# A change to a kernel

A Trainium2 kernel in raw Bass. Each change is traced through the code before it is run; then its result is given, and at the end why.

## The inputs

The reference program's inputs, by name, type and shape:

~~~text
L0_attn_x: float32 [16, 256, 128]
L0_attn_w_qkv: float32 [384, 128]
L0_attn_b_qkv: float32 [384]
L0_attn_w_proj: float32 [128, 128]
L0_attn_b_proj: float32 [128]
L0_attn_pos_independent: float32 [32, 2]
L0_ffn_Wqkv: float32 [6, 128, 3072]
L0_ffn_q_scale: float32 [6, 64]
L0_ffn_k_scale: float32 [6, 64]
L0_ffn_Wo: float32 [6, 1024, 128]
L0_ffn_ln_g: float32 [6, 128]
L0_ffn_ln_b: float32 [6, 128]
L0_ffn_W1: float32 [6, 128, 682]
L0_ffn_b1: float32 [6, 682]
L0_ffn_W2: float32 [6, 341, 128]
L0_ffn_b2: float32 [6, 128]
~~~

## The kernel

This version passes the check below. Parts that the changes do not touch are left out, as marked.

~~~python
from contextlib import ExitStack
import concourse.bass as bass
import numpy as np
from concourse import mybir
F32 = mybir.dt.float32
BF16 = mybir.dt.bfloat16
F32R = mybir.dt.float32r
ALU = mybir.AluOpType
ACT = mybir.ActivationFunctionType
AX = mybir.AxisListType.X
P = 128
B, T, D = 16, 256, 128
TQ = T // P
H = 16
HD0 = D // H
STRIP = 32
HPC0 = P // STRIP
NC0 = H // HPC0
NP0 = H // 2
VW0 = STRIP + HD0
HD = 64
HPC = P // HD
NCH = H // HPC
L = 6
WIN = 32
FI = 341
FC = 3
KB = P + WIN
SPAN = P + KB
S0W = 3 * P
EPS = 1e-5
MASKED = -1e30
BIG = 3.0e38
NORM_MAX = 1e12
SWAP = [(r + 16) % 32 for r in range(32)]
ORDER = [16 * a + r if r < 16 else HD // 2 + 16 * a + r - 16 for a in range(2) for r in range(32)]
C_ID, C_CAUSAL, C_LOCAL, C_COS, C_SIN, C_BLK, C_CEN, C_ONE, C_POS = 0, 128, 512, 800, 1312, 1824, 1952, 2080, 2081
C_N = C_POS + 4 * P
A_Q, A_K, A_V, A_P, A_N = 0, 512, 1024, 1152, 1280
V_BQ, V_BK, V_BV, V_BP, V_POS, V_N = 0, 4, 8, 9, 10, 11
WCH = 2 * P
W_V = NCH * WCH
W_SC = W_V + NCH * P
WA_N = W_SC + 4
VH = NCH * P // 2
VSTEP = (0, 3, 4, 7)
B1_AT = 2 * P + 16
F_O = 0
F_1 = F_O + NCH * P
F_G = F_1 + 2 * FC * P
F_B = F_G + 1
# ... lines 52 to 54 left out
WF_N = F_B2 + 1
def sequence_kernel(nc, x, consts, toeplitz, hope_w, hope_v, attn_w, ffn_w, out):
    with ExitStack() as ctx:
        def sb(name, shape, dt=F32):
            return ctx.enter_context(nc.sbuf_tensor(name, shape, dt))
        def sem(name):
            return ctx.enter_context(nc.semaphore(name))
        stream = sb("stream", [P, B * T])
        skip = sb("skip", [P, B * T])
        cst = sb("cst", [P, C_N])
# ... lines 65 to 71 left out
        blkr = sb("blkr", [P, P], F32R)
# ... lines 73 to 78 left out
        def sb0(name, shape, dt=F32):
            return first.enter_context(nc.sbuf_tensor(name, shape, dt))
# ... lines 81 to 104 left out
        sq = sb("sq", [P, 2, T])
        sqh = sb("sqh", [P, 2, T], F32R)
        sqr = sb("sqr", [P, 2, T], F32R)
# ... lines 108 to 130 left out
        def bank(name):
            return ctx.enter_context(nc.psum_tensor(name, [P, 512], F32))
        def pair(name):
            return ctx.enter_context(nc.psum_tensor(name, [P, 2, 512], F32))
        OO, FF = bank("OO"), bank("FF")
        SS, QY, TN = pair("SS"), pair("QY"), pair("TN")
        S0, S1 = SS[:, 0, :], SS[:, 1, :]
        QK, YY = QY[:, 0, :], QY[:, 1, :]
        TT, NV = TN[:, 0, :], TN[:, 1, :]
# ... lines 140 to 155 left out
        n_done = sem("n_done")
# ... lines 157 to 180 left out
        kr_ready = sem("kr_ready")
        rq_ready = sem("rq_ready")
# ... lines 183 to 186 left out
        sqr_ready = sem("sqr_ready")
# ... lines 188 to 239 left out
        FIRST = 1
        block = ctx.enter_context(nc.Block())
        def slot(t, n):
            return t[:, bass.ds(n * T, T)]
        def attention0(eng, prepare, body, finish):
            prepare()
            body(0, False, False, True)
            body(1, True, False, True)
            with eng.Fori(2, B - 1) as b:
                body(b, True, True, True)
            body(B - 1, True, True, False)
            finish()
        def present(p, lag, k0, k1):
            return k0 if p >= lag else k1
        def pipeline(eng, step):
            def sequence(l, s, par, k1=True, k2=True, k3=True, role=None, more=True):
                if role == "first":
                    at = (0, B - 1, B - 2, B - 3, 1)
# ... lines 258 to 267 left out
            def middle(l):
                for s in range(3, B - 1):
                    sequence(l, s, s % 2)
# ... lines 271 to 281 left out
            for p in range(NCH):
                step(L - 1, L * B, (None, B - 1, B - 2, B - 3, None), p, False, True, True, True, None, 0)
            for p in range(NCH):
                step(L - 1, L * B + 1, (None, None, B - 1, B - 2, None), p, False, False, True, True, None, 1)
            for p in range(NCH - 1):
                step(L - 1, L * B + 2, (None, None, None, B - 1, None), p, False, False, False, True, None, 0)
        @block.sync
        def _(sp):
            def load_x(g):
                w = B // 4
                return sp.dma_start(stream[:, g * w * T:(g + 1) * w * T].rearrange("p (b t) -> p b t", t=T),
                                    x[g * w:(g + 1) * w].rearrange("b p t -> p b t"))
            load_x(0).then_inc(x0_in, 16)
            sp.dma_start(hv[:, :], hope_v).then_inc(hope_in, 16)
            sp.dma_start(hw[:, :], hope_w).then_inc(hope_in, 16)
            sp.dma_start(cst[:, :], consts).then_inc(consts_in, 16)
            sp.dma_start(toep[:, :], toeplitz).then_inc(toep_in, 16)
            for g in range(1, 4):
# ... lines 300 to 325 left out
        def _(pe):
            mm = nc.tensor.matmul
            for own in (pos_done, c0_done, var_done, q0_done, k0_done, v0_done, s0_done, t0_done, pv0_done,
                        y0_done, qk_done, v_done, s_done, n_done, pv_done, t_done, y_done,
                        cen_done, fvar_done, b1_done, w1_done, w2_done):
                pe.sem_inc(own, FIRST)
            def centre(src):
                mm(FF[:, 0:T], cen, src, start=True, stop=True).then_inc(c0_done, 1)
            def variance(e):
                pe.wait_ge(dsq_ready, e + 1 + FIRST)
                mm(FF[:, T:2 * T], mean_w[:, :], dsq[:, :], start=True, stop=True).then_inc(var_done, 1)
            def project(at, r, own):
                for i in range(2):
                    c = 2 * r + i
                    last = mm(FF[:, i * T:(i + 1) * T], hw[:, at + c * P:at + (c + 1) * P], xn[:, :],
                              start=True, stop=True)
                last.then_inc(own, 1)
            def prepare():
# ... lines 344 to 349 left out
                for c in range(NC0):
                    last = mm(OO[:, c:c + 1], cst[0:64, C_POS + c * P:C_POS + (c + 1) * P],
                              hv[0:64, V_POS:V_POS + 1], start=True, stop=True)
                last.then_inc(pos_done, 1)
# ... lines 354 to 358 left out
            def body(b, prev, far, nxt):
                for j in range(NP0):
                    G = b * NP0 + j
# ... lines 362 to 377 left out
                    if nxt and j == 3:
                        if not prev:
                            pe.wait_ge(x_in, 48)
                        pe.wait_ge(v0_ready, b + 1 + FIRST)
                        centre(slot(stream, b + 1))
                    if prev and j == 7:
                        pe.wait_ge(x1_ready, b + FIRST)
                        centre(slot(skip, b - 1))
                    if prev or j >= 2:
                        transposes0(G, j % 2, prev or j >= 3)
                    if prev or j >= 3:
                        values0(b, j)
                    if j == 2:
                        pe.wait_ge(k0_ready, 2 * b + 2 + FIRST)
                        for t in range(TQ):
                            last = mm(FF[:, t * P:(t + 1) * P], xn[:, t * P:(t + 1) * P], hw[:, A_V:A_V + P],
                                      start=True, stop=True)
# ... lines 395 to 400 left out
            def scores0(b, j, prev):
                G = b * NP0 + j
                sx = (SS, QY)[j % 2]
                c = j // 2
                if j in (0, 4):
                    pe.wait_ge(q0_ready, 2 * b + j // 4 + 1 + FIRST)
                    pe.wait_ge(k0_ready, 2 * b + j // 4 + 1 + FIRST)
                if prev or j >= 2:
                    pe.wait_ge(p0_ready, G - 1 + FIRST)
                if not prev:
                    pe.wait_ge(bias0_ready, j + 1 + FIRST)
                    pe.wait_ge(casts_ready, 3 + FIRST)
                ts = slice(j * S0W, (j + 1) * S0W)
                mm(sx[:, 0, 0:S0W], identr[:, :], tr[:, ts], start=True, stop=False)
                mm(sx[:, 0, 0:S0W], identr[:, :], th[:, ts], start=False, stop=False)
                mm(sx[:, 1, 0:S0W], identb[:, :], causalb[:, :], start=True, stop=False)
                for t, (lo, hi) in enumerate(((0, P), (P, S0W))):
                    for i in range(2):
                        f = STRIP * (2 * i + j % 2)
                        last = mm(sx[:, i, lo:hi], qh[f:f + STRIP, c, t * P:(t + 1) * P], kh[f:f + STRIP, c, 0:hi - lo],
                                  start=False, stop=(t == TQ - 1))
                last.then_inc(s0_done, 1)
            def transposes0(G, par, old):
                pe.wait_ge(sc0_ready, G - 1 + FIRST)
                if old:
                    pe.wait_ge(pt0_ready, G - 2 + FIRST)
                for i in range(2):
                    for k in range(3):
                        last = nc.tensor.transpose(TN[:, i, k * P:(k + 1) * P], pp0[:, par, i, k * P:(k + 1) * P], ident)
                last.then_inc(t0_done, 1)
            def values0(b, j):
# ... lines 432 to 436 left out
                par, hh = jj % 2, jj % HPC0
                for t in range(TQ):
                    for i in range(2):
                        ct = 2 * i + jj // HPC0
                        o = OO[ct * STRIP:(ct + 1) * STRIP, t * P:T]
                        w = v0[:, t, ct, hh * STRIP:(hh + 1) * STRIP]
                        m = pt0[:, par, i, 0:T] if t == 0 else pt0[:, par, i, T:S0W]
                        last = mm(o, w, m, start=(hh == 0 and t == 0), stop=(hh == HPC0 - 1 and t == TQ - 1),
                                  skip_group_check=True)
                last.then_inc(pv0_done, 1)
            def output(b, ks):
                pe.wait_ge(k0_ready, ks + FIRST)
                pe.wait_ge(aot0_ready, b + 1 + FIRST)
                mm(FF[:, 0:T], hw[:, A_P:A_P + P], aot0[:, :], start=True, stop=True).then_inc(y0_done, 1)
            def finish():
                variance(2 * B - 2)
                for j in range(3):
                    if j < 2:
                        transposes0(B * NP0 + j, j % 2, True)
                    values0(B, j)
                pe.wait_ge(ln_ready, 2 * B - 1 + FIRST)
                output(B - 1, 2 * B)
                pe.wait_ge(x1_ready, B + FIRST)
                centre(slot(skip, B - 1))
                variance(2 * B - 1)
            attention0(pe, prepare, body, finish)
            def turned(G, p, k0, k1):
                if present(p, 4, k0, k1):
                    pe.wait_ge(sc_ready, G - 3 + FIRST)
                    pe.wait_ge(pt_ready, G - 4 + FIRST)
                    for i in range(HPC):
                        for t in range(TQ):
                            k, at_key = TQ * i + t, KB * t
                            last = nc.tensor.transpose(TT[:, k * P:(k + 1) * P],
                                                       pp[:, p % 2, i, at_key:at_key + P], ident)
                    last.then_inc(t_done, 1)
            def step(l, n, at, p, k0, k1, k2, k3, role, odd):
                G = n * NCH + p
                if k0:
                    w, qk = p * WCH, QK
                    if role == "first":
                        pe.wait_ge(low_ready, l * NCH + p + 1 + FIRST)
                    if p == 0:
                        pe.wait_ge(xr_ready, 2 * n + 2 + FIRST)
                    pe.wait_ge(sqr_ready, G + FIRST)
                    for i in range(2):
                        c = w + i * P
                        o = qk[:, i * T:(i + 1) * T]
                        mm(o, wr[:, c:c + P], xh[:, odd, :], start=True, stop=False)
                        mm(o, wh[:, c:c + P], xr[:, odd, :], start=False, stop=False)
                        last = mm(o, wh[:, c:c + P], xh[:, odd, :], start=False, stop=True)
                    last.then_inc(qk_done, 1)
                behind = odd and k2 and p >= 5
                if not behind:
                    turned(G, p, k0, k1)
                if present(p, 2, k0, k1):
                    par = p % 2
                    pe.wait_ge(max_ready, G - 2 + FIRST)
                    pe.wait_ge(kr_ready, G - 1 + FIRST)
                    for i, sc in enumerate((S0, S1)):
                        f = HD * i
                        mm(sc[:, 0:P], qkr[f:f + HD, par, 0:P], kr[f:f + HD, par, 0:P], start=True, stop=True)
                    for i, sc in enumerate((S0, S1)):
                        f = HD * i
                        last = mm(sc[:, P:SPAN], qkr[f:f + HD, par, P:T], kr[f:f + HD, par, P - WIN:T],
                                  start=True, stop=True)
                    last.then_inc(s_done, 1)
                if present(p, 1, k0, k1):
                    par = (p - 1) % 2
                    pe.wait_ge(sqr_ready, G + FIRST)
                    if p >= 2 or not (k0 and not k1):
                        pe.wait_ge(kr_ready, G - 1 + FIRST)
                        pe.wait_ge(rq_ready, G - 1 + FIRST)
                    if role == "second" and p == 7:
                        pe.wait_ge(b1_ready, l + 1 + FIRST)
                    mm(NV[:, 0:T], blkr[:, :], sqh[:, par, :], start=True, stop=False)
                    mm(NV[:, 0:T], blkr[:, :], sqr[:, par, :], start=False, stop=True)
                    for t in range(TQ):
                        last = mm(NV[:, T + 2 * t:T + 2 * t + 2], sq[:, par, t * P:(t + 1) * P],
                                  cst[:, C_BLK:C_BLK + P:HD], start=True, stop=True)
                    last.then_inc(n_done, 1)
                if behind:
                    turned(G, p, k0, k1)
                if k1 and p == 5:
                    pe.wait_ge(xs2_ready, n + FIRST)
                    if k2:
                        pe.wait_ge(fval_ready, (n - 1) * FC + FIRST)
                        pe.wait_ge(fgate_ready, (n - 1) * FC + FIRST)
                    if k0:
                        pe.wait_ge(v_ready, 4 * n + 3 + FIRST)
                    mm(FF[:, 0:T], cen, xs2[:, :], start=True, stop=True).then_inc(cen_done, 1)
                if k1 and p == 6:
                    pe.wait_ge(fdsq_ready, n + FIRST)
                    if k3:
                        pe.wait_ge(xnew_ready, n - 2 + FIRST)
                    mm(FF[:, T:2 * T], mean_w[:, :], dsq[:, :], start=True, stop=True).then_inc(fvar_done, 1)
                if k2 and 1 <= p < 3:
                    up(n - 2, p)
                if k0 and p in VSTEP:
                    g = VSTEP.index(p)
                    h, t = g // TQ, g % TQ
                    vb = FF if p in (3, 4) else YY
                    if role == "first":
                        pe.wait_ge(vlow_ready, l * 2 + h + 1 + FIRST)
                    if p == 3 and k2:
                        pe.wait_ge(fval_ready, (n - 1) * FC + FIRST)
                        pe.wait_ge(fgate_ready, (n - 1) * FC + FIRST)
                    if p == 7 and k1:
                        pe.wait_ge(xm_ready, n + FIRST)
                    pe.wait_ge(v_ready, 4 * n + g + FIRST)
                    ts, ws = slice(t * P, (t + 1) * P), slice(h * VH, (h + 1) * VH)
                    mm(vb[:, :], xh[:, odd, ts], wvr[:, ws], start=True, stop=False)
                    mm(vb[:, :], xr[:, odd, ts], wvh[:, ws], start=False, stop=False)
                    mm(vb[:, :], xh[:, odd, ts], wvh[:, ws], start=False, stop=True).then_inc(v_done, 1)
                if k1 and 1 <= p <= 4:
                    if p == 1 and role == "second":
# ... lines 553 to 556 left out
                    for c in (2 * p - 2, 2 * p - 1):
                        last = mm(YY[:, 0:T], wf[:, F_O + c * P:F_O + (c + 1) * P], aot[:, 1 - odd, c, :],
                                  start=(c == 0), stop=(c == NCH - 1))
                    if p == 4:
                        last.then_inc(y_done, 1)
                if k3 and p == 5:
                    if role is None or role == "last":
                        pe.wait_ge(w2_in, l * 16 + 16)
                    pe.wait_ge(fh_ready, n - 2 + FIRST)
                    pe.wait_ge(xnew_ready, n - 3 + FIRST)
                    if k2:
                        pe.wait_ge(fval_ready, (n - 1) * FC + FIRST)
                        pe.wait_ge(fgate_ready, (n - 1) * FC + FIRST)
                    for j in range(FC):
                        last = mm(FF[:, T:2 * T], wf[:, F_2 + j * P:F_2 + (j + 1) * P], fval[:, 1 - odd, j, :],
                                  start=(j == 0), stop=(j == FC - 1))
                    last.then_inc(w2_done, 1)
                if present(p, 4, k0, k1):
                    par, c = p % 2, (p - 4) % NCH
                    pe.wait_ge(pt_ready, G - 3 + FIRST)
                    pe.wait_ge(ptp_ready, G - 3 + FIRST)
                    pe.wait_ge(aot_ready, G - 4 + FIRST)
                    if p == 4:
                        pe.wait_ge(v_ready, 4 * n + 2 + FIRST)
                    if p == 0:
                        pe.wait_ge(v_ready, 4 * n + FIRST)
                    for i in range(HPC):
                        mm(OO[i * HD:(i + 1) * HD, 0:KB], vs[:, 0, c, i, :], pt[:, par, i, 0, :],
                           start=True, stop=False, skip_group_check=True)
                    for i in range(HPC):
                        last = mm(OO[i * HD:(i + 1) * HD, P:T], vs[:, 1, c, i, :], pt[:, par, i, 1, 0:P],
                                  start=False, stop=True, skip_group_check=True)
                    last.then_inc(pv_done, 1)
                if k2 and p == 0:
                    up(n - 2, 0)
                if role == "second" and p == 6:
                    pe.wait_ge(w1_in, l * 16 + 16)
                    pe.wait_ge(kr_ready, G + FIRST)
                    pe.wait_ge(rq_ready, G + FIRST)
                    for c in range(2 * FC):
                        last = mm(NV[:, B1_AT + c:B1_AT + c + 1], wf[:, F_1 + c * P:F_1 + (c + 1) * P],
                                  wf[:, F_B:F_B + 1], start=True, stop=True)
                    last.then_inc(b1_done, 1)
                if role == "second" and p == 7:
                    pe.wait_ge(w1r_ready, l + 1 + FIRST)
            def up(m, j):
                pe.wait_ge(nr_ready, m + 1 + FIRST)
                if j:
                    pe.wait_ge(fval_ready, m * FC + j + FIRST)
                for i in range(2):
                    c = (2 * j + i) * P
                    o = FF[:, i * T:(i + 1) * T]
                    mm(o, w1r[:, c:c + P], nh[:, :], start=True, stop=False)
                    mm(o, w1h[:, c:c + P], nr[:, :], start=False, stop=False)
                    last = mm(o, w1h[:, c:c + P], nh[:, :], start=False, stop=True)
                last.then_inc(w1_done, 1)
            pipeline(pe, step)
        @block.vector
        def _(dve):
            v = nc.vector
            for own in (setup_ready, casts_ready, hbias_ready, ln_ready, k0_ready, v0_ready,
                        max0_ready, pt0_ready, rec0_ready, aot0_ready, x1_ready, tables_ready, clear_ready, v_ready,
                        qkc_ready, qkx_ready, kr_ready, rq_ready, max_ready, ptp_ready, rec_ready, aot_ready,
                        sqr_ready, xm_ready, xs2_ready, fxn_ready, w1g_ready, b1_ready, fval_ready, xnew_ready, total_ready):
                dve.sem_inc(own, FIRST)
            def scale(dst, e):
                dve.wait_ge(rstd_ready, e + 1 + FIRST)
                v.tensor_tensor(dst, FF[:, 0:T], rstd[:, :], ALU.mult).then_inc(ln_ready, 1)
            v.memset(mean_w[:, :], 1.0 / D)
            v.memset(eps[:, :], EPS)
            v.memset(v0[:, :, :, :], 0.0)
            v.memset(xs2[:, :], 0.0).then_inc(setup_ready, 1)
            dve.wait_ge(setup_ready, 1 + FIRST)
            dve.wait_ge(consts_in, 16)
            v.tensor_copy(identb[:, :], ident).then_inc(casts_ready, 1)
            v.tensor_copy(causalb[:, :], cst[:, C_CAUSAL:C_CAUSAL + S0W]).then_inc(casts_ready, 1)
            v.tensor_copy(identr[:, :], ident).then_inc(casts_ready, 1)
            v.tensor_copy(blkr[:, :], blk)
            dve.wait_ge(hope_in, 32)
            v.tensor_scalar(hbias[:, 0:4], hv[:, V_BQ:V_BQ + 4], HD0 ** -0.5, cst[:, C_ONE:C_ONE + 1],
                            ALU.mult, ALU.add)
            scale(xn[:, :], 0)
# ... lines 639 to 641 left out
            def k_evac(b, r):
                dve.wait_ge(k0_done, 2 * b + r + 1 + FIRST)
                for i in range(2):
                    c = 2 * r + i
                    last = v.tensor_scalar(kh[:, c, :], FF[:, i * T:(i + 1) * T], hbias[:, 4 + c:5 + c], None, ALU.add)
                last.then_inc(k0_ready, 1)
            def prepare():
                k_evac(0, 0)
            def body(b, prev, far, nxt):
                for j in range(NP0):
                    G = b * NP0 + j
# ... lines 653 to 657 left out
                    if nxt and j == 4:
                        scale(xn[:, :], 2 * b if prev else 1)
                    if prev or j >= 1:
                        reciprocal(G, (j - 1) % 2, prev or j >= 3)
                    dve.wait_ge(s0_done, G + 1 + FIRST)
                    if prev or j >= 2:
                        dve.wait_ge(p0_ready, G - 1 + FIRST)
                    v.tensor_reduce(nmax0[:, j % 2, 0:2], sx[:, :, 0:P], AX, ALU.max, negate=True)
                    v.tensor_reduce(nmax0[:, j % 2, 2:4], sx[:, :, P:S0W], AX, ALU.max, negate=True)\
                        .then_inc(max0_ready, 1)
                    if prev or j >= 2:
                        pt_evac(G, j % 2, prev or j >= 4)
                    if j == 2:
                        if prev:
                            out_evac(b - 1)
                        dve.wait_ge(v0_done, b + 1 + FIRST)
                        v.tensor_copy(v0[:, :, :, :].rearrange("p t c (h w) -> p t c h w", w=VW0)[:, :, :, :, 0:HD0],
                                      FF[:, 0:T].rearrange("p (t c h e) -> p t c h e", t=TQ, c=NC0, h=HPC0))\
                            .then_inc(v0_ready, 1)
                    if nxt and j == 5:
# ... lines 678 to 680 left out
            def reciprocal(G, par, old):
                dve.wait_ge(p0_ready, G + FIRST)
                if old:
                    dve.wait_ge(sc0_ready, G - 2 + FIRST)
                v.reciprocal(rec0[:, par, :], psum0[:, par, :]).then_inc(rec0_ready, 1)
            def pt_evac(G, par, old):
                dve.wait_ge(t0_done, G - 1 + FIRST)
                if old:
                    dve.wait_ge(pv0_done, G - 3 + FIRST)
                v.tensor_copy(pt0[:, par, :, :], TN[:, :, 0:S0W]).then_inc(pt0_ready, 1)
            def out_evac(b):
                dve.wait_ge(pv0_done, (b + 1) * NP0 + FIRST)
                dve.wait_ge(y0_done, b + FIRST)
                v.tensor_scalar(aot0[:, :], OO[:, 0:T], hv[:, V_BV:V_BV + 1], None, ALU.add).then_inc(aot0_ready, 1)
            def add_x(b):
                dve.wait_ge(y0_done, b + 1 + FIRST)
                v.scalar_tensor_tensor(slot(skip, b), FF[:, 0:T], hv[:, V_BP:V_BP + 1], slot(stream, b),
                                       ALU.add, ALU.add).then_inc(x1_ready, 1)
            def finish():
                scale(slot(stream, B - 2), 2 * B - 2)
                reciprocal(B * NP0, 1, True)
                pt_evac(B * NP0, 0, True)
                pt_evac(B * NP0 + 1, 1, True)
                out_evac(B - 1)
                add_x(B - 1)
                scale(slot(stream, B - 1), 2 * B - 1)
            attention0(dve, prepare, body, finish)
            def step(l, n, at, p, k0, k1, k2, k3, role, odd):
                G = n * NCH + p
                if role == "first" and p == 0:
                    dve.wait_ge(qkc_ready, l * B * NCH + FIRST)
                    dve.wait_ge(wa_in, l * 16 + 16)
                    for i in range(2):
                        last = v.tensor_scalar(cosw[:, i * T:(i + 1) * T], cst[:, C_COS + i * T:C_COS + (i + 1) * T],
                                               wa[:, W_SC + 2 * i:W_SC + 2 * i + 1], None, ALU.mult)
                    last.then_inc(tables_ready, 1)
                    dve.wait_ge(tables_ready, l + 1 + FIRST)
                if k1 and p == 5 and not (odd and k2):
                    shifted(n, at)
                if present(p, 4, k0, k1):
                    dve.wait_ge(sc_ready, G - 3 + FIRST)
                    if present(p, 6, k0, k1):
                        dve.wait_ge(pv_done, G - 5 + FIRST)
                    v.transpose(pt[P - WIN:P, p % 2, :, 0, P:KB], pp[0:WIN, p % 2, :, P:KB]).then_inc(ptp_ready, 1)
                if k2 and 1 <= p <= 3:
                    value(n - 2, p - 1, odd, k3)
                if k3 and p == 6:
                    if role is None or role == "last":
                        dve.wait_ge(w2_in, l * 16 + 16)
                    dve.wait_ge(w2_done, n - 2 + FIRST)
                    dve.wait_ge(xm_ready, n - 2 + FIRST)
                    if k1:
                        dve.wait_ge(fdsq_ready, n + FIRST)
                    x = slot(stream, at[3])
                    v.scalar_tensor_tensor(x, FF[:, T:2 * T], wf[:, F_B2:F_B2 + 1], x, ALU.add, ALU.add)\
                        .then_inc(xnew_ready, 1)
                if k0:
                    dve.wait_ge(qk_done, G + 1 + FIRST)
                    if p >= 2 or k1:
                        dve.wait_ge(qkr_ready, G - 1 + FIRST)
                    qk = QK
                    v.tensor_tensor(qkc[:, p % 2, :], qk[:, :], cosw[:, :], ALU.mult).then_inc(qkc_ready, 1)
                    v.stream_shuffle(qkx[:, p % 2, :], qk[:, :], SWAP).then_inc(qkx_ready, 1)
                late = odd and k2 and p == 4
                if not late:
                    sums(G, p, k0, k1)
                if role == "second" and p == 7:
                    dve.wait_ge(b1_done, l + 1 + FIRST)
                    v.tensor_tensor(b1g[:, :], NV[:, B1_AT:B1_AT + 2 * FC], wf[:, F_B1:F_B1 + 2 * FC], ALU.add)\
                        .then_inc(b1_ready, 1)
                masked(G, p, k0, k1)
                if k0:
                    dve.wait_ge(sq_ready, G + 1 + FIRST)
                    v.tensor_tensor(sqr[:, p % 2, :], QK[:, T:2 * T], sqh[:, p % 2, :], ALU.subtract).then_inc(sqr_ready, 1)
                turn = odd and k2 and p == 3
                if not turn:
                    unit(G, p, k0, k1)
                if k1 and p == 7:
                    dve.wait_ge(frstd_ready, n + FIRST)
                    v.tensor_tensor(xn[:, :], FF[:, 0:T], rstd[:, :], ALU.mult).then_inc(fxn_ready, 1)
                if k1 and p == 6:
                    dve.wait_ge(xs2_ready, n + FIRST)
                    x = slot(stream, at[1])
                    v.tensor_tensor(x, YY[:, 0:T], x, ALU.add).then_inc(xm_ready, 1)
                if k0 and p in VSTEP:
                    g = VSTEP.index(p)
                    h, t = g // TQ, g % TQ
                    dve.wait_ge(v_done, 4 * n + g + 1 + FIRST)
                    if k1:
                        dve.wait_ge(pv_done, (n - 1) * NCH + 4 * (h + 1) + FIRST)
                    v.tensor_copy(vs[:, t, 4 * h:4 * (h + 1), :, :].rearrange("p c i e -> p (c i e)"), (FF if p in (3, 4) else YY)[:, :])\
                        .then_inc(v_ready, 1)
                if role == "second" and p == 5:
                    dve.wait_ge(w1_in, l * 16 + 16)
                    dve.wait_ge(w1r_ready, l + FIRST)
                    v.tensor_scalar(w1g[:, :], wf[:, F_1:F_G], wf[:, F_G:F_G + 1], None, ALU.mult)\
                        .then_inc(w1g_ready, 1)
                if present(p, 4, k0, k1):
                    c = (p - 4) % NCH
                    dve.wait_ge(pv_done, G - 3 + FIRST)
                    if c == 0 and k1:
                        dve.wait_ge(y_done, n - 1 + FIRST)
                    v.tensor_copy(aot[:, odd if p >= 4 else 1 - odd, c, :], OO[:, 0:T]).then_inc(aot_ready, 1)
                if turn:
                    unit(G, p, k0, k1)
                if late and k1:
                    shifted(n, at)
                if late:
                    sums(G, p, k0, k1)
            def shifted(n, at):
                dve.wait_ge(y_done, n + FIRST)
                x = slot(stream, at[1])
                v.tensor_tensor(xs2[0:HD, :], YY[0:HD, 0:T], x[0:HD, :], ALU.add)
                v.tensor_tensor(xs2[HD:P, 1:T], YY[HD:P, 0:T - 1], x[HD:P, 0:T - 1], ALU.add)\
                    .then_inc(xs2_ready, 1)
            def sums(G, p, k0, k1):
                if present(p, 3, k0, k1):
                    dve.wait_ge(p_ready, G - 2 + FIRST)
                    if present(p, 5, k0, k1):
                        dve.wait_ge(sc_ready, G - 4 + FIRST)
                    v.reciprocal(rec[:, (p - 3) % 2, :], psum[:, (p - 3) % 2, :]).then_inc(rec_ready, 1)
            def unit(G, p, k0, k1):
                if present(p, 1, k0, k1):
                    par = (p - 1) % 2
                    dve.wait_ge(rn_ready, G + FIRST)
                    dve.wait_ge(qkr_ready, G + FIRST)
                    if present(p, 3, k0, k1):
                        dve.wait_ge(s_done, G - 2 + FIRST)
                        dve.wait_ge(max_ready, G - 2 + FIRST)
                    v.scalar_tensor_tensor(kr[:, par, :], NV[:, 0:T], NORM_MAX, qkr[:, par, T:2 * T],
                                           ALU.min, ALU.mult).then_inc(kr_ready, 1)
                    v.tensor_scalar(rq[:, par, :], NV[:, T:T + 4], NORM_MAX, -1.0, ALU.min, ALU.mult).then_inc(rq_ready, 1)
            def masked(G, p, k0, k1):
                if present(p, 2, k0, k1):
                    par = p % 2
                    dve.wait_ge(consts_in, 16)
                    dve.wait_ge(s_done, G - 1 + FIRST)
                    dve.wait_ge(rq_ready, G - 1 + FIRST)
                    if present(p, 4, k0, k1):
                        dve.wait_ge(t_done, G - 3 + FIRST)
                        dve.wait_ge(ptp_ready, G - 3 + FIRST)
                    for i in range(HPC):
                        for t, (lo, hi) in enumerate(((0, P), (P, SPAN))):
                            k = HPC * t + i
                            last = v.tensor_tensor_reduce(pp[:, par, i, lo:hi], SS[:, i, lo:hi],
                                                          cst[:, C_LOCAL + lo:C_LOCAL + hi], rq[:, par, k:k + 1], BIG,
                                                          ALU.add, ALU.min, nb[:, par, k:k + 1])
                    last.then_inc(max_ready, 1)
            def value(m, j, par, k3):
                dve.wait_ge(fgate_ready, m * FC + j + 1 + FIRST)
                if j == 0 and k3:
                    dve.wait_ge(w2_done, m - 1 + FIRST)
                v.tensor_scalar(fval[:, par, j, :], FF[:, 0:T], b1g[:, 2 * j:2 * j + 1], None, ALU.add)\
                    .then_inc(fval_ready, 1)
# ... lines 835 to 847 left out
        def _(act):
# ... lines 849 to 855 left out
            def squares(e):
                act.wait_ge(c0_done, e + 1 + FIRST)
                a(dsq[:, :], FF[:, 0:T], ACT.Square).then_inc(dsq_ready, 1)
            def deviation(e):
                act.wait_ge(var_done, e + 1 + FIRST)
                a(logv[:, :], FF[:, T:2 * T], ACT.Ln, bias=eps[:, 0:1]).then_inc(log_ready, 1)
                act.wait_ge(log_ready, e + 1 + FIRST)
                a(rstd[:, :], logv[:, :], ACT.Exp, scale=-0.5).then_inc(rstd_ready, 1)
            def q_evac(b, r):
                act.wait_ge(q0_done, 2 * b + r + 1 + FIRST)
                for i in range(2):
                    c = 2 * r + i
                    last = a(qh[:, c, :], FF[:, i * T:(i + 1) * T], ACT.Identity, bias=hbias[:, c:c + 1],
                             scale=HD0 ** -0.5)
                last.then_inc(q0_ready, 1)
            def prepare():
                squares(0)
                deviation(0)
                act.wait_ge(hbias_ready, 1 + FIRST)
                q_evac(0, 0)
            def body(b, prev, far, nxt):
                for j in range(NP0):
                    G = b * NP0 + j
# ... lines 879 to 891 left out
                    act.wait_ge(max0_ready, G + 1 + FIRST)
                    if prev or j >= 2:
                        act.wait_ge(t0_done, G - 1 + FIRST)
                        act.wait_ge(rec0_ready, G - 1 + FIRST)
                    for i in range(2):
                        for t, (lo, hi) in enumerate(((0, P), (P, S0W))):
                            k = 2 * t + i
                            last = a(pp0[:, j % 2, i, lo:hi], sx[:, i, lo:hi], ACT.Exp, bias=nmax0[:, j % 2, k:k + 1],
                                     accum_out=psum0[:, j % 2, k:k + 1])
                    last.then_inc(p0_ready, 1)
            def finish():
                deviation(2 * B - 2)
                squares(2 * B - 1)
                deviation(2 * B - 1)
            attention0(act, prepare, body, finish)
            def split(k, c):
                ws = slice(c * WCH, (c + 1) * WCH)
                a(wh[:, ws], wa[:, ws], ACT.Copy).then_inc(high_ready, 1)
            def vsplit(k, h):
                ws = slice(h * VH, (h + 1) * VH)
                a(wvh[:, ws], wa[:, W_V + h * VH:W_V + (h + 1) * VH], ACT.Copy).then_inc(vhigh_ready, 1)
            def shift(m, par, src):
                a(xh[0:HD, par, :], src[0:HD, :], ACT.Copy)
                a(xh[HD:P, par, 1:T], src[HD:P, 0:T - 1], ACT.Copy).then_inc(xh_ready, 1)
            def step(l, n, at, p, k0, k1, k2, k3, role, odd):
                G = n * NCH + p
                turn = odd and k2 and p == 3
                if turn:
                    nc.scalar.preload_act_table_set("gelu_and_others")
                if present(p, 4, k0, k1):
                    act.wait_ge(t_done, G - 3 + FIRST)
                    if present(p, 6, k0, k1):
                        act.wait_ge(pv_done, G - 5 + FIRST)
                    a(pt[:, p % 2, :, :, 0:P], TT[:, :].rearrange("p (i t q) -> p i t q", i=HPC, t=TQ), ACT.Copy)\
                        .then_inc(pt_ready, 1)
                if k0:
                    act.wait_ge(qkx_ready, G + 1 + FIRST)
                    if p >= 2 or k1:
                        act.wait_ge(n_done, G - 1 + FIRST)
                    a(sqh[:, p % 2, :], QK[:, T:2 * T], ACT.Square).then_inc(sqh_ready, 1)
                    a(sq[:, p % 2, :], QK[:, 0:T], ACT.Square)
                    act.wait_ge(sqh_ready, G + 1 + FIRST)
                    a(QK[:, T:2 * T], QK[:, T:2 * T], ACT.Square).then_inc(sq_ready, 1)
                if not turn:
                    norms(G, p, k0, k1)
                if k1 and p == 5:
                    act.wait_ge(cen_done, n + FIRST)
                    if k3:
                        act.wait_ge(w2_done, n - 2 + FIRST)
                    a(dsq[:, :], FF[:, 0:T], ACT.Square).then_inc(fdsq_ready, 1)
                if k1 and p == 7:
                    act.wait_ge(fvar_done, n + FIRST)
                    a(logv[:, :], FF[:, T:2 * T], ACT.Ln, bias=eps[:, 0:1]).then_inc(flog_ready, 1)
                    act.wait_ge(flog_ready, n + FIRST)
                    a(rstd[:, :], logv[:, :], ACT.Exp, scale=-0.5).then_inc(frstd_ready, 1)
                if k2 and p in (1, 2):
                    gate(n - 2, p, odd, k3)
                if turn:
                    act.wait_ge(fgate_ready, (n - 1) * FC + FIRST)
                    a(fgate[:, :, :, :], fgate[:, :, :, :], ACT.Gelu).then_inc(fact_ready, 2)
                    nc.scalar.preload_act_table_set("natural_log_exp_and_others")
                    norms(G, p, k0, k1)
                else:
                    if odd and k2 and p == 4:
                        exponentials(G - 1, 3, k0, k1)
                    exponentials(G, p, k0, k1)
                if p == 1 and k0 and at[4] is not None:
                    if k1:
                        act.wait_ge(qk_done, n * NCH + FIRST)
                        act.wait_ge(v_done, 4 * n + FIRST)
                    shift(n + 1, 1 - odd, slot(stream, at[4]))
                if k1 and p == 7:
                    act.wait_ge(fxn_ready, n + FIRST)
                    act.wait_ge(w1_done, (n - 1) * FC + FIRST)
                    a(nh[:, :], xn[:, :], ACT.Copy).then_inc(nh_ready, 1)
                if k2 and p == 0:
                    gate(n - 2, 0, odd, k3)
                if role == "first" and not k1 and p + 1 < NCH:
                    split(p + 1, p + 1)
                if role == "last" and at[4] is not None:
                    if p == 0:
                        act.wait_ge(wa_in, l * 16 + 32)
                    act.wait_ge(qk_done, G + 1 + FIRST)
                    split((l + 1) * NCH + p, p)
                    if p in (3, 7):
                        act.wait_ge(v_done, 4 * n + 2 * (p // 4 + 1) + FIRST)
                        vsplit((l + 1) * 2 + p // 4, p // 4)
                if role == "second" and p == 5:
                    act.wait_ge(w1g_ready, l + 1 + FIRST)
                    act.wait_ge(w1_done, (n - 1) * FC + FIRST)
                    a(w1h[:, :], w1g[:, :], ACT.Copy).then_inc(w1h_ready, 1)
                if role == "second" and p == 7:
                    act.wait_ge(b1_ready, l + 1 + FIRST)
            def norms(G, p, k0, k1):
                if present(p, 1, k0, k1):
                    act.wait_ge(n_done, G + FIRST)
                    act.wait_ge(rn_ready, G - 1 + FIRST)
                    a(lg[:, :], NV[:, 0:T + 4], ACT.Ln).then_inc(log2_ready, 1)
                    act.wait_ge(log2_ready, G + FIRST)
                    a(NV[:, 0:T + 4], lg[:, :], ACT.Exp, scale=-0.5).then_inc(rn_ready, 1)
            def exponentials(G, p, k0, k1):
                if present(p, 2, k0, k1):
                    par = p % 2
                    act.wait_ge(max_ready, G - 1 + FIRST)
                    if present(p, 4, k0, k1):
                        act.wait_ge(rec_ready, G - 3 + FIRST)
                    for i in range(HPC):
                        for t, (lo, hi) in enumerate(((0, P), (P, SPAN))):
                            k = HPC * t + i
                            last = a(pp[:, par, i, lo:hi], pp[:, par, i, lo:hi], ACT.Exp, bias=nb[:, par, k:k + 1],
                                     scale=-1.0, accum_out=psum[:, par, k:k + 1])
                    last.then_inc(p_ready, 1)
            def gate(m, j, par, k3):
                act.wait_ge(w1_done, m * FC + j + 1 + FIRST)
                if j == 0 and k3:
                    act.wait_ge(fh_ready, m - 1 + FIRST)
                a(fgate[:, par, j, :], FF[:, T:2 * T], ACT.Identity, bias=b1g[:, 2 * j + 1:2 * j + 2])\
                    .then_inc(fgate_ready, 1)
# ... lines 1010 to 1017 left out
        def _(pool):
# ... lines 1019 to 1022 left out
            def split(k, c):
                ws = slice(c * WCH, (c + 1) * WCH)
                pool.wait_ge(high_ready, k + 1 + FIRST)
                g.tensor_tensor(wr[:, ws], wa[:, ws], wh[:, ws], ALU.subtract).then_inc(low_ready, 1)
            def vsplit(k, h):
                ws = slice(h * VH, (h + 1) * VH)
                pool.wait_ge(vhigh_ready, k + 1 + FIRST)
                g.tensor_tensor(wvr[:, ws], wa[:, W_V + h * VH:W_V + (h + 1) * VH], wvh[:, ws], ALU.subtract)\
                    .then_inc(vlow_ready, 1)
            def shift(m, par, src):
                pool.wait_ge(xh_ready, m + 1 + FIRST)
                g.tensor_tensor(xr[0:HD, par, :], src[0:HD, :], xh[0:HD, par, :], ALU.subtract).then_inc(xr_ready, 1)
                pool.wait_ge(xr_ready, 2 * m + 1 + FIRST)
                g.tensor_tensor(xr[HD:P, par, 1:T], src[HD:P, 0:T - 1], xh[HD:P, par, 1:T], ALU.subtract)\
                    .then_inc(xr_ready, 1)
                pool.wait_ge(xr_ready, 2 * m + 2 + FIRST)
            def scaled(G, p, k0, k1):
                if present(p, 3, k0, k1):
                    par = (p - 3) % 2
                    pool.wait_ge(rec_ready, G - 2 + FIRST)
                    g.tensor_tensor(pp[:, par, 0, 0:P], pp[:, par, 0, 0:P], rec[:, par, 0:1].to_broadcast([P, P]),
                                    ALU.mult)
                    for k in range(1, HPC * TQ):
                        i, t = k % HPC, k // HPC
                        lo, hi = (0, P) if t == 0 else (P, SPAN)
                        last = g.tensor_scalar(pp[:, par, i, lo:hi], pp[:, par, i, lo:hi], rec[:, par, k:k + 1], 1.0,
                                               ALU.mult, ALU.mult)
                    last.then_inc(sc_ready, 1)
            def step(l, n, at, p, k0, k1, k2, k3, role, odd):
                G = n * NCH + p
                if role == "first" and p == 0:
                    pool.wait_ge(wa_in, l * 16 + 16)
                    for i in range(2):
                        last = g.tensor_tensor(sinw[:, i * T:(i + 1) * T], cst[:, C_SIN + i * T:C_SIN + (i + 1) * T],
                                               wa[:, W_SC + 2 * i + 1:W_SC + 2 * i + 2].to_broadcast([P, T]), ALU.mult)
                    last.then_inc(sinw_ready, 1)
                    pool.wait_ge(sinw_ready, l + 1 + FIRST)
                if k0:
                    pool.wait_ge(qkx_ready, G + 1 + FIRST)
                    g.tensor_tensor(qks[:, p % 2, :], qkx[:, p % 2, :], sinw[:, :], ALU.mult).then_inc(qks_ready, 1)
                late = odd and k2 and p == 4
                if not late:
                    scaled(G, p, k0, k1)
                if k0:
                    par = p % 2
                    pool.wait_ge(qks_ready, G + 1 + FIRST)
                    if p >= 2 or k1:
                        pool.wait_ge(s_done, G - 1 + FIRST)
                        pool.wait_ge(kr_ready, G - 1 + FIRST)
                    g.tensor_tensor(qkr[:, par, :], qkc[:, par, :], qks[:, par, :], ALU.add).then_inc(qkr_ready, 1)
                if k3 and p == 4:
                    pool.wait_ge(fact_ready, (n - 1 if odd else n - 2) + FIRST)
                    pool.wait_ge(fval_ready, (n - 2) * FC + FIRST)
                    g.tensor_tensor(fval[:, 1 - odd, :, :], fval[:, 1 - odd, :, :], fgate[:, 1 - odd, :, :], ALU.mult)\
                        .then_inc(fh_ready, 1)
                if late:
                    scaled(G, p, k0, k1)
                if k1 and p == 7:
                    pool.wait_ge(nh_ready, n + FIRST)
                    g.tensor_tensor(nr[:, :], xn[:, :], nh[:, :], ALU.subtract).then_inc(nr_ready, 1)
                if p == 2 and k0 and at[4] is not None:
                    shift(n + 1, 1 - odd, slot(stream, at[4]))
                if role == "first" and not k1 and p + 1 < NCH:
                    split(p + 1, p + 1)
                if role == "last" and at[4] is not None:
                    split((l + 1) * NCH + p, p)
                    if p in (3, 7):
# ... lines 1090 to 1099 left out
            def prepare():
                pass
            def body(b, prev, far, nxt):
                for j in range(NP0):
                    if prev or j >= 1:
                        scale0(b * NP0 + j, (j - 1) % 2)
            def scale0(G, par):
                pool.wait_ge(rec0_ready, G + FIRST)
                g.tensor_tensor(pp0[:, par, 0, 0:P], pp0[:, par, 0, 0:P], rec0[:, par, 0:1].to_broadcast([P, P]), ALU.mult)
                for k in range(1, 2 * TQ):
                    i, t = k % 2, k // 2
                    lo, hi = (0, P) if t == 0 else (P, S0W)
                    last = g.tensor_scalar(pp0[:, par, i, lo:hi], pp0[:, par, i, lo:hi], rec0[:, par, k:k + 1], 1.0,
                                           ALU.mult, ALU.mult)
                last.then_inc(sc0_ready, 1)
            def finish():
                scale0(B * NP0, 1)
# ... lines 1117 to 1124 left out
def constants():
# ... lines 1126 to 1135 left out
    c[:, C_CEN:C_CEN + P] = np.eye(P) - 1.0 / D
    half = np.arange(0, HD, 2, dtype=np.float32)
    inv_freq = (np.float32(1.0) / np.float32(10000.0) ** (half / np.float32(HD))).astype(np.float32)
    t = np.arange(T, dtype=np.float32)
    fr = t[:, None] * inv_freq[None]
    fr = np.concatenate([fr, fr], 1)
    base = ((half + np.float32(0.4 * HD)) / np.float32(1.4 * HD)).astype(np.float32)
    scale = base[None].astype(np.float64) ** ((t - T // 2) / np.float32(WIN // 2))[:, None].astype(np.float64)
    scale = np.concatenate([scale, scale], 1)
    cos, sin = np.cos(fr.astype(np.float64)), np.sin(fr.astype(np.float64))
    sign = np.where(np.arange(HD) < HD // 2, -1.0, 1.0)[None]
    for k, sc in enumerate((8.0 * scale, 1.0 / scale)):
        at = C_COS + k * T
        c[:, at:at + T] = np.tile((cos * sc).T[ORDER], (2, 1))
        at = C_SIN + k * T
        c[:, at:at + T] = np.tile((sin * sign * sc).T[ORDER], (2, 1))
    c[:, C_BLK:C_BLK + P] = np.kron(np.eye(2), np.ones((HD, HD)))
    rows = np.arange(HPC0) * STRIP + HD0
    c[rows, C_ONE] = 1.0
# ... lines 1155 to 1171 left out
def kernel(**inputs):
# ... lines 1173 to 1225 left out
    for name, arr in (("x", x), ("consts", consts), ("toeplitz", toeplitz), ("hope_w", hope_w), ("hope_v", hope_v),
# ... lines 1227 to 1229 left out
        args.append(nc.dram_tensor(f"in_{name}", arr.shape, mybir.dt.from_np(arr.dtype), kind="ExternalInput").ap())
    args.append(nc.dram_tensor("out_y", (B, D, T), F32, kind="ExternalOutput").ap())
# ... lines 1232 to 1235 left out
~~~

## The check

Each version is built for the chip and then run in the instruction-level simulator with its race detector on. The run must end, and the outputs must be finite and agree with the reference within bounds. A version can fail by a data race, a semaphore race, a deadlock, NaN or inf, wrong values, a read of memory that it has not written, or a refusal by the build. The simulator fills memory that was never written with NaN and refuses most reads of bytes that still belong to an earlier tile.

## Change 1, to the kernel above

~~~diff
--- before.py
+++ after.py
@@ -501,20 +501,10 @@
                         last = mm(sc[:, P:SPAN], qkr[f:f + HD, par, P:T], kr[f:f + HD, par, P - WIN:T],
                                   start=True, stop=True)
                     last.then_inc(s_done, 1)
-                if present(p, 1, k0, k1):
-                    par = (p - 1) % 2
-                    pe.wait_ge(sqr_ready, G + FIRST)
-                    if p >= 2 or not (k0 and not k1):
-                        pe.wait_ge(kr_ready, G - 1 + FIRST)
-                        pe.wait_ge(rq_ready, G - 1 + FIRST)
+                if present(p, 1, k0, k1) and not (odd and k2 and p == 3):
                     if role == "second" and p == 7:
                         pe.wait_ge(b1_ready, l + 1 + FIRST)
-                    mm(NV[:, 0:T], blkr[:, :], sqh[:, par, :], start=True, stop=False)
-                    mm(NV[:, 0:T], blkr[:, :], sqr[:, par, :], start=False, stop=True)
-                    for t in range(TQ):
-                        last = mm(NV[:, T + 2 * t:T + 2 * t + 2], sq[:, par, t * P:(t + 1) * P],
-                                  cst[:, C_BLK:C_BLK + P:HD], start=True, stop=True)
-                    last.then_inc(n_done, 1)
+                    norms(G - 1, p - 1)
                 if behind:
                     turned(G, p, k0, k1)
                 if k1 and p == 5:
@@ -597,8 +587,21 @@
                         last = mm(NV[:, B1_AT + c:B1_AT + c + 1], wf[:, F_1 + c * P:F_1 + (c + 1) * P],
                                   wf[:, F_B:F_B + 1], start=True, stop=True)
                     last.then_inc(b1_done, 1)
+                if odd and k2 and p == 2:
+                    norms(G, p)
                 if role == "second" and p == 7:
                     pe.wait_ge(w1r_ready, l + 1 + FIRST)
+            def norms(g, p):
+                    par = p % 2
+                    pe.wait_ge(sqr_ready, g + 1 + FIRST)
+                    pe.wait_ge(kr_ready, g + FIRST)
+                    pe.wait_ge(rq_ready, g + FIRST)
+                    mm(NV[:, 0:T], blkr[:, :], sqh[:, par, :], start=True, stop=False)
+                    mm(NV[:, 0:T], blkr[:, :], sqr[:, par, :], start=False, stop=True)
+                    for t in range(TQ):
+                        last = mm(NV[:, T + 2 * t:T + 2 * t + 2], sq[:, par, t * P:(t + 1) * P],
+                                  cst[:, C_BLK:C_BLK + P:HD], start=True, stop=True)
+                    last.then_inc(n_done, 1)
             def up(m, j):
                 pe.wait_ge(nr_ready, m + 1 + FIRST)
                 if j:
@@ -752,9 +755,7 @@
                 if k0:
                     dve.wait_ge(sq_ready, G + 1 + FIRST)
                     v.tensor_tensor(sqr[:, p % 2, :], QK[:, T:2 * T], sqh[:, p % 2, :], ALU.subtract).then_inc(sqr_ready, 1)
-                turn = odd and k2 and p == 3
-                if not turn:
-                    unit(G, p, k0, k1)
+                unit(G, p, k0, k1)
                 if k1 and p == 7:
                     dve.wait_ge(frstd_ready, n + FIRST)
                     v.tensor_tensor(xn[:, :], FF[:, 0:T], rstd[:, :], ALU.mult).then_inc(fxn_ready, 1)
@@ -781,8 +782,6 @@
                     if c == 0 and k1:
                         dve.wait_ge(y_done, n - 1 + FIRST)
                     v.tensor_copy(aot[:, odd if p >= 4 else 1 - odd, c, :], OO[:, 0:T]).then_inc(aot_ready, 1)
-                if turn:
-                    unit(G, p, k0, k1)
                 if late and k1:
                     shifted(n, at)
                 if late:
@@ -917,6 +916,7 @@
                 G = n * NCH + p
                 turn = odd and k2 and p == 3
                 if turn:
+                    norms(G, p, k0, k1)
                     nc.scalar.preload_act_table_set("gelu_and_others")
                 if present(p, 4, k0, k1):
                     act.wait_ge(t_done, G - 3 + FIRST)
@@ -950,7 +950,6 @@
                     act.wait_ge(fgate_ready, (n - 1) * FC + FIRST)
                     a(fgate[:, :, :, :], fgate[:, :, :, :], ACT.Gelu).then_inc(fact_ready, 2)
                     nc.scalar.preload_act_table_set("natural_log_exp_and_others")
-                    norms(G, p, k0, k1)
                 else:
                     if odd and k2 and p == 4:
                         exponentials(G - 1, 3, k0, k1)
~~~

### Trace

1. The diff, hunk by hunk.
- PE `step`, norm block: the inline code becomes a call `norms(G - 1, p - 1)` under `present(p, 1, k0, k1) and not (odd and k2 and p == 3)`. It touches bank NV, sqh, sqr, sq, blkr, n_done, and waits on sqr_ready, kr_ready, rq_ready. The guard `p >= 2 or not (k0 and not k1)` goes.
- PE, end of step: new `if odd and k2 and p == 2: norms(G, p)`, with the new helper `norms(g, p)`.
- DVE: `unit` always runs in its ordinary place, including odd p == 3.
- DVE: the late `unit` is removed.
- ACT: the turn case calls `norms` before the gelu preload.
- ACT: the late `norms` after Gelu is removed.

2. Does the helper keep the wait values of the ordinary call? With g = G-1, sqr_ready is awaited at g+1 = G and kr_ready and rq_ready at g = G-1, as before (FIRST added throughout). At G = 1 the newly unconditional waits ask for 0+FIRST = 1, which DVE's initial `sem_inc` supplies. In a drain step with p = 0, `par = -1 % 2` is 1, matching the old expression. The ordinary call is equivalent.

3. Does the early call read complete data in an ordinary odd sequence? Take n = 3: p = 2 gives G = 26. PE first issues norms(25, 1), taking n_done to 26 above FIRST. It then finishes the step and calls norms(26, 2), with par 0. The wait `sqr_ready >= 27+FIRST` is met by DVE's sqr of this step, which itself waits for sq_ready 27, placed on ACT's last of three squares. The skill's page "PSUM — Partial Sum Buffer" calls ScalarE a strict FIFO with engine-attached increments on completion, so sqh and sq are covered.

4. Could that call overwrite NV while unit(26) or ACT uses it? ACT's norms(26) reads and rewrites NV, then increments rn_ready to 26. DVE's unit waits for that, reads NV twice, and increments kr_ready and rq_ready to 26. The helper waits for both at 26. ACT and DVE are out of the bank before PE writes, and TT is the other bank of the pair.

5. Can the early wait lock an ordinary sequence? DVE's unit(26) needs rn_ready 26, which needs n_done 26, issued earlier by PE in the same step. It needs qkr_ready 26 from Pool's p = 1 step. Its s_done 24 and max_ready 24 come from step 25. DVE's earlier work at p = 2 needs gate index 1, from ACT's p = 1, and qk_done 27, from the start of PE's step. None needs PE's p = 3, so it proceeds.

6. ACT's turn at G = 27: norms now waits for n_done 27, already given by step 26, before any p = 3 work of DVE. Ln and Exp run while `natural_log_exp_and_others` is active, and the gelu preload follows. rn_ready reaches 27, which meets the rn_ready wait of DVE's unit(27). Its writes to kr and rq par 0 replace the values of g = 24; s_done 25 covers the scoring reads and max_ready 25 covers the masked reads. No table or buffer problem arises here.

7. Did a consumer rely on the later position of unit or norms? PE step 28 awaits aot_ready 24 for OO, and v_ready separately for FF. Pool's fval product awaits fact_ready and fval_ready itself. Pool's qkr write at 28 awaits s_done 27 and kr_ready 27. ACT's sqh write at 28 awaits n_done 27, the par 0 reader just moved. These orderings are all explicit.

8. Does the new call fire only where a norm exists? The old block stood behind `present(p, 1, k0, k1)`, which for p = 2 returns k0. The new line `if odd and k2 and p == 2:` tests neither k0 nor k1. The printed end of `pipeline` contains `step(L - 1, L * B + 1, (None, None, B - 1, B - 2, None), p, False, False, True, True, None, 1)` for p in range(NCH). There k0 = False, k1 = False, k2 = True, odd = 1.

9. That step at p = 2: n = 6*16+1 = 97, G = 97*8+2 = 778. The condition holds, so PE executes norms(778, 2) and issues `pe.wait_ge(sqr_ready, 779 + FIRST)`, a wait for 780. The only sqr_ready increment in the steps is DVE's, under `if k0:`, once per step of a real sequence. There are L*B*NCH = 6*16*8 = 768 of them, so with the initial 1 the semaphore ends at 769. Is that total consistent with the passing code? In the first drain sequence n = 96, p = 0 has G = 768, and `sqr_ready >= 768+FIRST` = 769 is exactly reached. The count agrees, and 780 is eleven above it.

10. Could anything raise the semaphore afterwards? DVE's drain steps have k0 False and skip the sqr line. kr_ready likewise falls short of 778: unit requires k0 for p >= 1 or k1 at p = 0, ending at 768. PE therefore stops for ever at p = 2 of n = 97. The lines left out of `sequence` cannot help, as the printed drain call is explicit.

11. What is left behind PE? At p = 5 of the same sequence k3 is True and PE would issue the w2 matmuls and w2_done for the penultimate item. DVE's p = 6 `dve.wait_ge(w2_done, n - 2 + FIRST)` then waits too, so xnew and the final outputs are never reached. The other callers are guarded: ACT's norms and DVE's unit both test `present` inside, so they do nothing in this drain step.

12. Weighing: the steady-state move is ordered by sqr_ready, kr_ready, rq_ready and n_done. The unguarded PE call in the odd drain sequence meets an unreachable semaphore value on every schedule, with no race found before it. The expected failure is a hang near the end of the run.

Verdict before the run: it deadlocks (chance of passing: 3 in 100).

### Result

The version deadlocked.

~~~text
DeadlockException: Deadlock detected!
simulate(): machine quiescent with 5 timeline(s) still parked — deadlock:
  The program has branches, so an instruction said to be still to come may never run.
  Core 0: PE is stuck at I-12752 (EventSemaphore, just before kernel.py:599): sqr_ready (Sem144) is 769 and must be >= 780. Everything found on this core that adds to it has run; DVE I-22422 (TensorTensor, kernel.py:757) is the last in program order.
  Core 0: DVE is stuck at I-22517 (EventSemaphore, just before kernel.py:738): w2_done (Sem121) is 95 and must be >= 96. PE I-12764 (Matmult, kernel.py:561) would add 1, but comes 9 instructions after I-12752, where PE is stuck; 1 more instruction would add to it.
  Core 0: ACT is stuck at I-33529 (EventSemaphore, just after kernel.py:952): barrier_Pool_Activation_PE_DVE_SP_release (Sem97) is 0 and must be >= 1. PL I-33538 (EventSemaphore) would add 4, but comes 1 instruction after I-33537, where PL is stuck.
  Core 0: SP is stuck at I-135 (DMACopy, kernel.py:322): total_ready (Sem152) is 1 and must be >= 2. DVE I-22524 (TensorTensor, kernel.py:843) would add 1, but comes 4 instructions after I-22517, where DVE is stuck; 3 more instructions would add to it.
  Core 0: PL is stuck at I-33537 (EventSemaphore, just after kernel.py:1075): barrier_Pool_Activation_PE_DVE_SP_gather (Sem96) is 1 and must be >= 4. PE I-33530 (Drain, just after kernel.py:561) would add 1, but comes 15 instructions after I-12752, where PE is stuck; 2 more instructions would add to it.
~~~

## Trying a fix

Steps 8 to 10 found this fault. PE stands just before kernel.py:599 with sqr_ready at 769, needing 780, the value step 9 gives for n = 97, p = 2. The moved call must require k0, as the `present` test at p = 3 does.

~~~diff
--- before.py
+++ after.py
@@ -588,5 +588,5 @@
                                   wf[:, F_B:F_B + 1], start=True, stop=True)
                     last.then_inc(b1_done, 1)
-                if odd and k2 and p == 2:
+                if k0 and odd and k2 and p == 2:
                     norms(G, p)
                 if role == "second" and p == 7:
~~~

With k0 False in sequence 97, PE skips the extra call and reaches the w2 matmuls that DVE needs for w2_done 96. Where k0 is True, the early call at p = 2 and the skipped one at p = 3 still pair, so n_done keeps one increment per index. The deadlock ended the run only in the drain, so most of the steady state had executed. A race report that the deadlock masked remains the main risk, and the explicit waits make it small. Chance of passing: 93 in 100.

The patched version passed the check.

The run confirms that the guarded call ends the deadlock and that no second fault shows under the race detector; the patched version was not run on a chip. It cures the fault: the added `k0` restores what `present` returns at p = 2 and adds no wait. It gives up nothing, since the early norm stays wherever k0 holds. ACT's `norms` and DVE's `unit` test `present` inside, so neither needs the same mend.

## Why change 1 failed

The deciding rule comes from the code and the message: a wait needs enough increments in the program to reach its count. Before the change `present(p, 1, k0, k1)`, which for p of 1 or more returns k0, kept the norm block out of every drain step with p of 1 or more. The new PE line left that protection behind. No chip run is shown, but the missing increments exist on no schedule, so a chip would hang too.

The trace in hindsight. The trace's forecast was right. Steps 8 and 9 decided it, and both hold: the guard without k0, then the awaited count that is never reached. Step 11 also foresaw DVE's stop at `w2_done`. Step 10 rightly set aside the left-out part of `sequence`, since the drain call is printed. What steps 3 to 7 hold about the steady-state move agrees with the patched version, which keeps that move and passed; this supports them in the simulator only.

To carry over. When a block moves out of a `present(...)` guard, evaluate the new condition in each step where the old guard was false, in the fill and in the drain, and compare the awaited value with the total of the increments.
